# A change to a kernel

A Trainium2 kernel in raw Bass. Each change is traced through the code before it is run; then its result is given, and at the end why.

## The inputs

The reference program's inputs, by name, type and shape:

~~~text
x: float32 [12500, 256]
src: int32 [200000]
dst: int32 [200000]
edge_weight1: float32 [200000, 1]
L0_gnn_Wq: float32 [256, 256]
L0_gnn_Wk: float32 [256, 256]
L0_gnn_Wv: float32 [256, 256]
L0_gnn_Wp: float32 [256, 256]
L0_gnn_bp: float32 [256]
L0_gnn_ln1_g: float32 [256]
L0_gnn_ln1_b: float32 [256]
L0_gnn_ln2_g: float32 [256]
L0_gnn_ln2_b: float32 [256]
L0_gnn_W1: float32 [256, 1024]
L0_gnn_b1: float32 [1024]
L0_gnn_W2: float32 [1024, 256]
L0_gnn_b2: float32 [256]
L1_gnn_W_lin: float32 [256, 256]
L1_gnn_b_lin: float32 [256]
L1_gnn_W_gat: float32 [256, 256]
L1_gnn_attn_l: float32 [8, 32]
L1_gnn_attn_r: float32 [8, 32]
L1_gnn_gat_bias: float32 [256]
~~~

## The kernel

This version passes the check below. Parts that the changes do not touch are left out, as marked.

~~~python
from contextlib import ExitStack
import concourse.bass as bass
from concourse import mybir
F32 = mybir.dt.float32
I32 = mybir.dt.int32
ALU = mybir.AluOpType
ACT = mybir.ActivationFunctionType
AXX = mybir.AxisListType.X
P = 128
N, D, H, E = 12500, 256, 8, 200000
HD = D // H
FFN = 4 * D
FC = FFN // P
NT = -(-N // P)
NPAD = NT * P
SPAN = 2 * P
NSPAN = -(-E // SPAN)
ST = 8
CH = 2 * ST
RW = CH + 1
NB = -(-(NSPAN + NT) // ST)
NS = NB * ST
LC = -(-NSPAN // P)
HV = H * (HD + 1)
KVW = D + HV
FTW = HV + H
BIG = 1.0e30
EPS = 1e-5
NOWHERE = 1 << 20
RING = (2, 4)
assert NB % 2 == 0 and NB >= 6 and NS > NSPAN + NT - 1
class Chain:
    def __init__(self, eng, sem, per):
        self.eng, self.sem, self.per, self.k, self.n = eng, sem, per, 0, 0
    def start(self, n):
        self.k, self.n = 0, n
    def did(self, ins):
        ins.then_inc(self.sem, 1)
        self.k += 1
    def sync(self):
        self.eng.wait_ge(self.sem, self.n * self.per + self.k)
    def seq(self, ins):
        self.did(ins)
        self.sync()
# ... lines 45 to 72 stand in the diff
    for t in range(8):
        at(t, t % 4, t // 4)
    with eng.Fori(2, NT // 4) as i:
        for quad in range(4):
            at(4 * i + quad, quad, i)
    for t in range(NT // 4 * 4, NT + 2):
        at(t, t % 4, t // 4)
def m_turns(eng, turn):
    for t in range(6):
        turn(t)
    with eng.Fori(6, NT) as t:
        turn(t)
    for t in range(NT, NT + 4):
        turn(t)
def on(k, t):
    return not isinstance(t, int) or k <= t < NT + k
def wait(eng, sem, count):
    if isinstance(count, int) and count <= 0:
        return
    eng.wait_ge(sem, count)
def build(nc, x, last, edges, Wq, Wk, Wv, Wp, bp, g1, b1n, g2, b2n, W1, b1, W2, b2,
          Wl, bl, Wg, al, ar, gb, out):
    ctx = ExitStack()
    with ctx:
        def sb(name, shape, dt=F32):
            return ctx.enter_context(nc.sbuf_tensor(name, shape, dt))
        def sem(name):
            return ctx.enter_context(nc.semaphore(name))
# ... lines 101 to 105 left out
        ft_tab = dram("ft_tab", (NPAD, FTW))
# ... lines 107 to 114 left out
        tile_of = sb("tile_of", [P, NS])
        same = sb("same", [P, NS])
        tile_row = sb("tile_row", [1, NS], I32)
        endstep = sb("endstep", [1, NT], I32)
        endf = sb("endf", [1, NT])
        last_i = sb("last_i", [P, LC], I32)
        last_t = sb("last_t", [P, LC], I32)
        last_f = sb("last_f", [P, LC])
        last_s = sb("last_s", [P, LC])
        mhalf = sb("mhalf", [P, 1])
        GW = max(RING[0] * CH * KVW, RING[1] * CH * FTW)
# ... lines 126 to 132 stand in the diff
        oh0 = sb("oh0", [P, 2, 2])
        prod = sb("prod", [P, 2, 2, D])
        absd = sb("absd", [P, 2, 4, P])
# ... lines 136 to 144 stand in the diff
        ats = sb("ats", [P, P + 1])
        wa = sb("wa", [P, 1])
        sred = sb("sred", [P, P])
        slk = sb("slk", [P, P])
        S = sb("S", [P, P])
# ... lines 150 to 161 left out
        bank = [ctx.enter_context(nc.psum_tensor(f"bank{i}", [P, 512], F32)) for i in range(8)]
# ... lines 163 to 183 left out
        at_in, at, atT, den = carve(HV), carve(D), carve(D), carve(2 * H)
        y, y2, h1, h1T, gT = carve(D), carve(D), carve(D), carve(D), carve(FFN)
        z, z2, xm, h2, h2T, hlT, xh = [carve(D) for _ in range(7)]
        fo, ero, wtmp = carve(FTW), carve(H), carve(D)
        used[0] = 0
# ... lines 189 to 194 stand in the diff
        cmpe = [ev[:, :, :, :].rearrange("p a k n -> p (a k n)")[:, c * NT:(c + 1) * NT] for c in range(LC)]
        S_ = {}
        for name in """const_made gather_free stats_made setup_loaded path_dve path_pe w_loaded
# ... lines 198 to 200 left out
            m_sxh m_sft m_rdacc m_fo m_xb m_hb m_h1b f_in0 f_in1 f_in2 f_in3 f_dve f_st0 f_st1""".split():
            S_[name] = sem(name)
# ... lines 203 to 212 stand in the diff
        ROW = 4
        M0, M1, M2 = 2, 5, 8
# ... lines 215 to 217 left out
        def hc(ap):
            return ap.rearrange("p (h c) -> p h c", h=H)
# ... lines 220 to 222 left out
        def _(sp):
# ... lines 224 to 226 left out
            def q_load(t, k):
                wait(sp, S_["q_dve"], QN * (t - 3))
                sp.dma_start(xts[k], x[bass.ds(t * P, P), :]).then_inc(S_[f"q_x{k}"], 16)
            def q_store(t, k):
                sp.wait_ge(S_["q_relu"], t + 1)
                sp.dma_start(h_tab[bass.ds(t * P, P), :], hts[k]).then_inc(S_[f"q_st{k}"], 16)
                sp.wait_ge(S_["q_vq"], t + 1)
                sp.wait_ge(S_["q_ka"], 2 * t + 2)
                sp.dma_start(kv_tab[bass.ds(t * P, P), :], kvos[k]).then_inc(S_[f"q_st{k}"], 16)
                sp.dma_start(q_tab[bass.ds(t * P, P), :], qos[k]).then_inc(S_[f"q_st{k}"], 16)
            def q_turn(t, k):
                if not isinstance(t, int) or t + 3 < NT:
                    q_load(t + 3, (k + 3) % 4)
                if not isinstance(t, int) or t >= 2:
# ... lines 241 to 245 left out
            with sp.Fori(1, (NT - 3) // 4) as i:
                for k in range(4):
                    q_turn(4 * i + k, k)
            for t in range((NT - 3) // 4 * 4, NT + 2):
                q_turn(t, t % 4)
# ... lines 251 to 283 stand in the diff
            for w, src in ((w_p, Wp), (w_1, W1), (w_2, W2), (w_l, Wl), (w_ge[:, :, 0:D], Wg)):
                sp.dma_start(w, src.rearrange("(k p) n -> p k n", p=P)).then_inc(S_["m_w"], 16)
# ... lines 286 to 291 left out
            def m_turn(t):
                if not isinstance(t, int) or t < NT:
                    wait(sp, S_["m_rdacc"], t)
                    e = sp.value_load(endstep[0:1, bass.ds(t, 1)], min_val=0, max_val=NS - 1)
                    sp.dma_start(at_in, sums[bass.ds(e * P, P), :]).then_inc(S_["m_acc"], 16)
                    wait(sp, S_["m_hb"], t)
                    sp.dma_start(ht, h_tab[bass.ds(t * P, P), :]).then_inc(S_["m_h"], 16)
                if not isinstance(t, int) or 2 <= t <= NT + 1:
                    wait(sp, S_["m_xb"], t - 2)
                    sp.dma_start(xt, x[bass.ds((t - 2) * P, P), :]).then_inc(S_["m_x"], 16)
                if not isinstance(t, int) or t >= 4:
                    u = t - 4
                    sp.wait_ge(S_["m_dve3"], u + 1)
                    sp.dma_start(xh_tab[bass.ds(u * P, P), :], xh).then_inc(S_["m_sxh"], 16)
                    sp.wait_ge(S_["m_fo"], 3 * u + 3)
                    sp.dma_start(ft_tab[bass.ds(u * P, P), :], fo).then_inc(S_["m_sft"], 16)
                    sp.dma_start(er_tab[bass.ds(u * P, P), :], ero).then_inc(S_["m_sft"], 16)
            m_turns(sp, m_turn)
            sp.wait_ge(S_["m_sxh"], 16 * NT)
            sp.wait_ge(S_["m_sft"], 32 * NT)
            edge_phase(1)
            sp.dma_start(v_gb, gb.partition_broadcast(P)).then_inc(S_["m_w"], 16)
            def f_load(t, k):
                wait(sp, S_["f_dve"], FIN * (t - 3))
                e = sp.value_load(endstep[0:1, bass.ds(t, 1)], min_val=0, max_val=NS - 1)
                sp.dma_start(fin_in[k], sums[bass.ds(e * P, P), :]).then_inc(S_[f"f_in{k}"], 16)
                sp.dma_start(fin_xh[k], xh_tab[bass.ds(t * P, P), :]).then_inc(S_[f"f_in{k}"], 16)
            def f_turn(t, k):
# ... lines 320 to 323 left out
                sp.dma_start(out[bass.ds(t * P, rows), :], fin_o[k % 2][0:rows, :]).then_inc(S_[f"f_st{k % 2}"], 16)
# ... lines 325 to 333 left out
            for par in range(2):
                sp.wait_ge(S_[f"f_st{par}"], 16 * (NT // 2))
        @block.gpsimd
        def _(pool):
# ... lines 338 to 342 left out
            pool.affine_select(out=ident[:, :], in_=ident[:, :], compare_op=ALU.not_equal, fill=1.0,
# ... lines 344 to 355 left out
            with pool.Fori(0, NT) as t:
                rstd(0, S_["q_rstd"], 2 * t, S_["q_rstd"])
            def edge_phase(layer):
# ... lines 359 to 378 stand in the diff
                if on(2, t):
                    pool.wait_ge(S_["m_dve1"], M1 * (t - 2) + M1)
                    wait(pool, S_["m_dve2"], M2 * (t - 3) + 1)
                    pool.tensor_tensor(h1b, h1, v_b2, ALU.add).then_inc(S_["m_h1b"], 1)
                for k, stage in ((2, 3), (3, 3), (1, 1)):
                    if on(stage, t):
                        rstd(k, S_[f"m_var{k}"], t - stage, S_[f"m_rs{k}"])
                if on(2, t):
                    pool.wait_ge(S_["m_x"], 16 * (t - 1))
                    wait(pool, S_["m_dve2"], M2 * (t - 3) + 5)
                    pool.tensor_tensor(xb, xt, v_b2n, ALU.add).then_inc(S_["m_xb"], 1)
                if on(0, t):
                    pool.wait_ge(S_["m_h"], 16 * (t + 1))
# ... lines 392 to 397 stand in the diff
            def copy(o, i_, s):
                act.activation(o, i_, ACT.Copy).then_inc(s, 1)
            act.wait_ge(S_["const_made"], 7)
            def q_turn(t, slots, laps):
                a, b, c = slots
                if not isinstance(t, int) or t < NT:
# ... lines 404 to 406 left out
                if not isinstance(t, int) or 1 <= t <= NT:
# ... lines 408 to 410 left out
                if not isinstance(t, int) or t >= 2:
                    act.wait_ge(S_["q_mm"], t - 1)
                    wait(act, S_[f"q_st{c}"], 48 * laps[2])
                    copy(kvos[c][:, 0:D], bank[2 + c % 2][:, 0:D], S_["q_ka"])
                    act.activation(qos[c], bank[2 + c % 2][:, D:2 * D], ACT.Copy,
# ... lines 416 to 473 stand in the diff
                act.dma_start(sums[bass.ds((B.n * ST + s) * P, P), :],
# ... lines 475 to 516 stand in the diff
                if on(2, t):
                    act.wait_ge(S_["m_tr1"], t - 1)
                    copy(h1T, bank[4][:, 0:D], S_["m_cp1"])
                if on(4, t):
                    u = t - 4
                    act.wait_ge(S_["m_mm3"], u + 1)
                    wait(act, S_["m_sft"], 32 * u)
                    copy(hv(fo[:, 0:HV])[:, :, 0:HD], hv(bank[7][:, 0:D]), S_["m_fo"])
                    copy(fo[:, HV:FTW], bank[7][:, D:D + H], S_["m_fo"])
                    copy(ero, bank[7][:, D + H:D + 2 * H], S_["m_fo"])
                if on(2, t):
                    u = t - 2
                    for f in range(FC):
                        if f % 4 == 0:
                            act.wait_ge(S_["m_w1"], 2 * u + f // 4 + 1)
                        act.activation(gT[:, f * P:(f + 1) * P], bank[2 + f // 4][:, (f % 4) * P:(f % 4 + 1) * P],
                                       ACT.Gelu, bias=v_b1[:, f:f + 1]).then_inc(S_["m_gelu"], 1)
# ... lines 534 to 536 left out
                if on(3, t):
# ... lines 538 to 541 left out
                    for c in range(2):
                        act.activation(hlT[:, c * P:(c + 1) * P], bank[6][:, c * P:(c + 1) * P], ACT.Identity,
                                       bias=v_bl[:, c:c + 1]).then_inc(S_["m_cp3"], 1)
# ... lines 545 to 547 left out
        def _(pe):
# ... lines 549 to 554 left out
            half = NS // 2
# ... lines 556 to 562 left out
            def q_turn(t, slots, laps):
                _, b, c = slots
                if not isinstance(t, int) or 1 <= t <= NT:
# ... lines 566 to 569 left out
                if not isinstance(t, int) or t >= 2:
# ... lines 571 to 577 left out
                    m.then_inc(S_["q_mm"], 1)
# ... lines 579 to 590 stand in the diff
                elif s == 0:
                    wait(pe, E_["smade"], B.c - 1)
                for k in range(2):
# ... lines 594 to 596 left out
                    else:
                        c = 2 * s + k
                        m = mm(bank[2 + B.par][:, c * H:(c + 1) * H], a, qs[:, s, 0:H])
# ... lines 600 to 617 stand in the diff
            def columns(B):
                pe.wait_ge(E_["xy_cp"], 2 * B.c + 2)
                mm(bank[7][:, 384:385], xy[0:1, 0, :], ones[0:1, 0:1])
# ... lines 621 to 668 stand in the diff
            def m_turn(t):
# ... lines 670 to 676 left out
                if on(2, t):
                    pe.wait_ge(S_["m_dve1"], M1 * (t - 2) + M1)
                    turned(4, 0, h1, S_["m_tr1"])
                if on(4, t):
# ... lines 681 to 720 left out
        def _(dve):
# ... lines 722 to 736 left out
            for c in range(LC):
                V.tensor_scalar(cmp_[c], steps[:, :], last_s[:, c:c + 1], None,
                                ALU.is_gt).then_inc(S_["path_pe"], 1)
# ... lines 740 to 742 left out
            half = NS // 2
# ... lines 744 to 751 left out
            V.tensor_copy(tile_row[:, :], tile_of[0:1, :]).then_inc(S_["path_dve"], 1)
            cq = Chain(dve, S_["q_dve"], QN)
            def q_turn(t, slots, laps):
                if not isinstance(t, int) or t < NT:
# ... lines 756 to 762 left out
                    V.tensor_scalar(vr[:, 0:1], mv[:, 0, 1:2], EPS, None, ALU.add).then_inc(S_["q_rstd"], 1)
                    dve.wait_ge(S_["q_rstd"], 2 * t + 2)
                    cq.did(V.tensor_scalar(qns[a], xts[a], mv[:, 0, 0:1], vr[:, 1:2],
                                           ALU.subtract, ALU.mult))
                    cq.end()
                if not isinstance(t, int) or t >= 2:
# ... lines 769 to 771 left out
                    V.tensor_copy(hv(kvos[c][:, D:KVW])[:, :, 0:HD],
# ... lines 773 to 826 stand in the diff
                    dve.wait_ge(E_["sadd"], 2 * B.n + 2)
                V.tensor_tensor(hc(S[:, :]), hc((sred, slk)[layer][:, :]),
                                bm[:, B.quad, :].unsqueeze(1).to_broadcast([P, H, CH]),
                                ALU.add).then_inc(E_["smade"], 1)
# ... lines 831 to 837 stand in the diff
            def leaky(B):
                dve.wait_ge(E_["sadd"], 2 * B.n + 1)
                V.scalar_tensor_tensor(slk[:, :], sred[:, :], 0.2, sred[:, :],
                                       ALU.mult, ALU.max).then_inc(E_["sadd"], 1)
# ... lines 842 to 848 stand in the diff
                                     ALU.add, ALU.max).then_inc(E_["scan_a"], 1)
            def row_scans(B):
# ... lines 851 to 859 stand in the diff
                r.seq(V.tensor_tensor_scan(Y[0:1, n:0:-1], w_[:, n:0:-1], f_[:, n:0:-1], -BIG,
                                           ALU.add, ALU.max))
# ... lines 862 to 864 left out
                r.did(V.tensor_copy(l_[:, 0:n].rearrange("p (h c) -> p h c", c=RW)[:, :, 0], u_[:, :, CH]))
# ... lines 866 to 872 stand in the diff
                V.tensor_tensor_scan(scan2[:, P:0:-1], ats[:, P:0:-1], scan1[:, P - 1::-1],
# ... lines 874 to 880 stand in the diff
                dve.wait_ge(E_["r_mm"], B.c + 1)
                dve.wait_ge(E_["oh0_made"], 2 * B.c + 2)
                V.tensor_scalar(rm[:, B.par, :], bank[7][:, 392:392 + H], oh0[:, B.par, 0:1],
# ... lines 884 to 901 stand in the diff
                                val.rearrange("p k (h w) -> p k h w", h=H),
                                hc(ex[:, B.par, :])[:, :, 2 * s:2 * s + 2].rearrange("p h k -> p k h")
                                .unsqueeze(3).to_broadcast([P, 2, H, HD + 1]),
                                ALU.mult).then_inc(E_["ev_made"], 1)
            def add(layer, B, s):
                dve.wait_ge(E_["agg"], B.c * ST + s + 1)
                if s:
                    prev = acc[:, B.par, s - 1, :]
                    dve.wait_ge(E_["accd"], B.c * ST + s)
# ... lines 911 to 973 stand in the diff
            c1.start(0)
            c1.seq(V.memset(fo[:, 0:HV], 1.0))
            for c in range(2):
                for k, v in enumerate((v_al, v_ar)):
                    c1.seq(V.tensor_tensor(wtmp, w_ge[:, c, 0:D], v, ALU.mult))
                    c1.seq(V.tensor_reduce(w_ge[:, c, D + k * H:D + (k + 1) * H], hv(wtmp), AXX, ALU.add))
            dve.sem_inc(S_["m_wge"], 1)
            def stats(ch, k, src):
# ... lines 982 to 984 left out
                V.tensor_scalar(vr[:, 2 * k:2 * k + 1], mv[:, k, 1:2], EPS, None, ALU.add).then_inc(S_[f"m_var{k}"], 1)
            def centre(ch, k, src, g, dst):
                ch.seq(V.scalar_tensor_tensor(dst, src, mv[:, k, 0:1], g, ALU.subtract, ALU.mult))
            def scale(ch, k, src, b, dst, n):
                dve.wait_ge(S_[f"m_rs{k}"], n + 1)
                ch.seq(V.scalar_tensor_tensor(dst, src, vr[:, 2 * k + 1:2 * k + 2], b, ALU.mult, ALU.add))
            def m_turn(t):
                if on(0, t):
# ... lines 993 to 998 left out
                    V.tensor_tensor(hv(at), hv(at_in)[:, :, 0:HD],
                                    den[:, H:2 * H].unsqueeze(2).to_broadcast([P, H, HD]),
                                    ALU.mult).then_inc(S_["m_rdacc"], 1)
# ... lines 1002 to 1011 left out
                if on(4, t):
                    dve.wait_ge(S_["m_tr3"], t - 3)
                    wait(dve, S_["m_sxh"], 16 * (t - 4))
                    V.tensor_tensor(xh, bank[5][:, D:2 * D], xm, ALU.add).then_inc(S_["m_dve3"], 1)
# ... lines 1016 to 1044 left out
            def f_turn(t, k, lap):
                par = k % 2
                cf.start(t)
                dve.wait_ge(S_[f"f_in{k}"], 32 * (lap + 1))
                wait(dve, S_[f"f_st{par}"], 16 * (2 * lap + k // 2))
# ... lines 1050 to 1068 left out
def kernel(**inputs):
# ... lines 1070 to 1077 left out
    dst = np.concatenate([a["dst"], i32(pad, NPAD - 1), i32(SPAN, NOWHERE)])
    prev = np.concatenate([i32(1, -1), dst[:-1]])
    bias = np.concatenate([a["edge_weight1"].reshape(-1).view(np.int32), i32(pad + SPAN, 0)])
# ... lines 1081 to 1091 left out
~~~

## The check

Each version is built for the chip and then run in the instruction-level simulator with its race detector on. The run must end, and the outputs must be finite and agree with the reference within bounds. A version can fail by a data race, a semaphore race, a deadlock, NaN or inf, wrong values, a read of memory that it has not written, or a refusal by the build. The simulator fills memory that was never written with NaN and refuses most reads of bytes that still belong to an earlier tile.

## Change 1, to the kernel above

~~~diff
--- before.py
+++ after.py
@@ -45,28 +45,15 @@
     def end(self):
         assert self.k == self.per, (self.k, self.per)
 class Blk:
-    def __init__(self, n, quad, lap, layer):
-        self.n, self.quad, self.lap, self.layer = n, quad, lap, layer
-        self.c = n + layer * NB
-        self.par, self.half = quad % 2, lap * 2 + quad // 2
-        self.slot, self.glap = (self.par, self.half) if RING[layer] == 2 else (quad, lap)
-    def next(self):
-        return Blk(self.n + 1, (self.quad + 1) % 4, self.lap + (self.quad + 1) // 4, self.layer)
-    def prev(self):
-        return Blk(self.n - 1, (self.quad - 1) % 4, self.lap - (1 if self.quad == 0 else 0), self.layer)
-def live(B):
-    return not isinstance(B.n, int) or 0 <= B.n < NB
+    def __init__(self, n, layer):
+        self.n, self.layer, self.c = n, layer, n + layer * NB
+        self.par, self.quad, self.half = n % 2, n % 4, n // 2
+        self.slot, self.glap = n % RING[layer], n // RING[layer]
+        self.live = 0 <= n < NB
+    def on(self, k):
+        return Blk(self.n + k, self.layer)
 def step_at(B, s):
-    while s < 0:
-        B, s = B.prev(), s + ST
-    while s >= ST:
-        B, s = B.next(), s - ST
-    return B, s
-def blk_at(b, layer):
-    return Blk(b, b % 4, b // 4, layer)
-def blocks(eng, layer, turn):
-    for b in range(NB + 2):
-        turn(blk_at(b, layer))
+    return B.on(s // ST), s % ST
 def tiles(eng, turn):
     def at(t, quad, lap):
         turn(t, [(quad - k) % 4 for k in range(3)], [lap - (quad < k) for k in range(3)])
@@ -126,7 +113,7 @@
         Gf = sb("Gf", [P, GW])[:, :]
         rows = [[Gf[:, k * CH * w:(k + 1) * CH * w].rearrange("p (c w) -> p c w", c=CH) for k in range(n)]
                 for n, w in ((RING[0], KVW), (RING[1], FTW))]
-        ef = sb("ef", [P, 4, CH, 4], I32)
+        ef = sb("ef", [P, NB, CH, 4], I32)
         qs = sb("qs", [P, ST, D])
         oh = sb("oh", [P, 4, CH, P])
         oht = sb("oht", [P, 2, 4, P])
@@ -136,9 +123,6 @@
         ev = sb("ev", [P, 4, 2, HV])
         acc = sb("acc", [P, 2, ST, HV])
         accr = sb("accr", [P, HV])
-        dloc = sb("dloc", [P, 4, CH])
-        samec = sb("samec", [P, 2, ST])
-        lk = sb("lk", [P, 4, CH])
         mt = sb("mt", [P, 2, CH])
         bm = sb("bm", [P, 4, CH])
         arep = sb("arep", [P, P])
@@ -189,6 +173,7 @@
         v_gb = carve(D)
         fin_in, fin_xh = [[carve(w) for _ in range(4)] for w in (HV, D)]
         fin_a, fin_o, fin_d = [[carve(w) for _ in range(2)] for w in (D, D, 2 * H)]
+        dloc, lk = [ef[:, :, :, k].bitcast(F32) for k in (1, 2)]
         ohf = oh[:, :, :, :].rearrange("p a c n -> p (a c n)")
         accf = acc[:, :, :, :].rearrange("p a s n -> p (a s n)")
         cmp_ = [(ohf if c < 4 else accf)[:, (c % 4) * NS:(c % 4 + 1) * NS] for c in range(LC)]
@@ -203,10 +188,10 @@
         E_ = {}
         for name in """dloc_made lk_made mt_made mt2_made bm_made arep_made pat ats_made ohd oh_made oht_tr
             oht_cp oh0_made qexp prodd redd sadd smade s_tr scan_a rows_mm rows_cp row xy_cp cols_mm scan_b rx_made
-            r_exp r_mm rm_made m_tr dmade ex_made ev_made agg accd resc samec_made init0 init1""".split():
+            r_exp r_mm rm_made m_tr dmade ex_made ev_made agg accd resc init0 init1""".split():
             E_[name] = sem(name)
         qld = [sem(f"qld{s}") for s in range(ST)]
-        efl = [[sem(f"efl{layer}{k}") for k in range(4)] for layer in range(2)]
+        efl = [sem(f"efl{k}") for k in range(4)]
         acs = [[sem(f"acs{layer}{p}") for p in range(2)] for layer in range(2)]
         gat = [[[sem(f"gat{p}_{s}") for s in range(ST)] for p in range(2)],
                [[sem(f"gath{k}")] for k in range(RING[1])]]
@@ -251,33 +236,28 @@
             for k in range(4):
                 sp.wait_ge(S_[f"q_st{k}"], 48 * len(range(k, NT, 4)))
             sp.wait_ge(S_["path_dve"], 1)
-            def q_rows(layer, B, s):
-                t = sp.value_load(tile_row[0:1, bass.ds(B.n * ST + s, 1)], min_val=0, max_val=NT - 1)
+            def tile(B, s):
+                return sp.value_load(tile_row[0:1, bass.ds(B.n * ST + s, 1)], min_val=0, max_val=NT - 1)
+            def q_rows(layer, B, s, t):
                 tab, w = (q_tab, D) if layer == 0 else (er_tab, H)
                 wait(sp, E_["qexp"], (B.c - 1) * ST + s + 1)
                 sp.dma_start(qs[:, s, 0:w], tab[bass.ds(t * P, P), :]).then_inc(qld[s], 16)
-            def edge_rows(layer, B, s):
-                step = B.n * ST + s
-                t = sp.value_load(tile_row[0:1, bass.ds(step, 1)], min_val=0, max_val=NT - 1)
-                m = nc.s_assert_within(sp.snap(step - t), 0, NSPAN,
+            def edge_rows(B, s, t):
+                m = nc.s_assert_within(sp.snap(B.n * ST + s - t), 0, NSPAN,
                                        skip_runtime_bounds_check_because="step = span + tile")
-                if s == 0:
-                    wait(sp, E_["smade"], B.c - 3)
-                sp.dma_start(ef[:, B.quad, 2 * s:2 * s + 2, :],
+                sp.dma_start(ef[:, B.n, 2 * s:2 * s + 2, :],
                              edges[bass.ds(m * P, P), :].rearrange("p (k f) -> p k f", f=4)
-                             ).then_inc(efl[layer][B.quad], 16)
+                             ).then_inc(efl[B.quad], 16)
             def edge_phase(layer):
-                def turn(B):
-                    ahead = B.next().next()
+                for b in range(2 if layer == 0 else 0):
                     for s in range(ST):
-                        if live(B):
-                            q_rows(layer, B, s)
-                        if live(ahead):
-                            edge_rows(layer, ahead, s)
-                for b in range(2):
+                        edge_rows(Blk(b, 0), s, tile(Blk(b, 0), s))
+                for b in range(NB):
+                    B, ahead = Blk(b, layer), Blk(b + 2, layer)
                     for s in range(ST):
-                        edge_rows(layer, blk_at(b, layer), s)
-                blocks(sp, layer, turn)
+                        q_rows(layer, B, s, tile(B, s))
+                        if layer == 0 and ahead.live:
+                            edge_rows(ahead, s, tile(ahead, s))
                 for par in range(2):
                     sp.wait_ge(acs[layer][par], 16 * ST * (NB // 2))
             edge_phase(0)
@@ -359,20 +339,22 @@
                 tab = (kv_tab, ft_tab)[layer]
                 ring = RING[layer]
                 def turn(B):
-                    if not live(B):
+                    if not B.live:
                         return
-                    pool.wait_ge(efl[layer][B.quad], 16 * ST * (B.lap + 1))
+                    if layer == 0:
+                        pool.wait_ge(efl[B.quad], 16 * ST * (B.n // 4 + 1))
                     for c in range(CH):
-                        if c % 2 == 0 and not (isinstance(B.n, int) and B.n < ring):
+                        if c % 2 == 0 and B.n >= ring:
                             pool.wait_ge(E_["ev_made"], (B.c - ring) * ST + c // 2 + 1)
                             pool.sem_inc(S_["gather_free"], 1)
                         elif c == 0:
                             pool.sem_inc(S_["gather_free"], 1)
                         pool.indirect_dma_start(
                             out=rows[layer][B.slot][:, c, :], out_offset=None, in_=tab,
-                            in_offset=bass.IndirectOffsetOnAxis(ap=ef[:, B.quad, c, 0:1], axis=0),
+                            in_offset=bass.IndirectOffsetOnAxis(ap=ef[:, B.n, c, 0:1], axis=0),
                         ).then_inc(gat[layer][B.slot][c // 2 if layer == 0 else 0], 16)
-                blocks(pool, layer, turn)
+                for b in range(NB + 2):
+                    turn(Blk(b, layer))
             edge_phase(0)
             pool.wait_ge(S_["m_w"], 16 * 15)
             def m_turn(t):
@@ -392,6 +374,8 @@
                     wait(pool, S_["m_dve1"], M1 * (t - 1) + 1)
                     pool.tensor_tensor(hb, ht, v_bp, ALU.add).then_inc(S_["m_hb"], 1)
             m_turns(pool, m_turn)
+            pool.wait_ge(S_["m_sxh"], 16 * NT)
+            pool.wait_ge(S_["m_sft"], 32 * NT)
             edge_phase(1)
         @block.scalar
         def _(act):
@@ -416,58 +400,47 @@
                                    scale=float(HD) ** -0.5).then_inc(S_["q_ka"], 1)
             tiles(act, q_turn)
             def distances(B, g):
-                n = B.c * 4 + g
-                act.wait_ge(E_["dloc_made"], B.c + 1)
-                wait(act, E_["oh_made"], n - 1)
+                if B.layer == 0 and g == 0:
+                    act.wait_ge(E_["dloc_made"], B.n + 1)
                 for k in range(4):
                     act.activation(absd[:, g % 2, k, :], lane[:, :], ACT.Abs, scale=-1.0,
-                                   bias=dloc[:, B.quad, 4 * g + k:4 * g + k + 1]).then_inc(E_["ohd"], 1)
+                                   bias=dloc[:, B.n, 4 * g + k:4 * g + k + 1]).then_inc(E_["ohd"], 1)
             def onehots(B, g):
-                n = B.c * 4 + g
-                wait(act, E_["agg"], (B.c - 4) * ST + 2 * g + 2)
-                act.wait_ge(E_["ohd"], 4 * n + 4)
+                act.wait_ge(E_["ohd"], 16 * B.c + 4 * g + 4)
                 act.activation(oh[:, B.quad, 4 * g:4 * g + 4, :].rearrange("p c n -> p (c n)"),
                                absd[:, g % 2, :, :].rearrange("p c n -> p (c n)"), ACT.Relu, scale=-1.0,
                                bias=ones[:, 0:1]).then_inc(E_["oh_made"], 1)
             def turned(B, g):
                 act.wait_ge(E_["oht_tr"], B.c * 4 + g + 1)
-                wait(act, E_["qexp"], B.c * ST + 2 * g - 2)
                 if g == 2:
                     act.wait_ge(E_["oh0_made"], 2 * B.c + 2)
                 copy(oht[:, g % 2, :, :].rearrange("p c n -> p (c n)"), bank[g % 2][:, :], E_["oht_cp"])
             def first_node(B):
                 act.wait_ge(E_["oht_cp"], B.c * 4 + 1)
-                wait(act, E_["rm_made"], B.c - 1)
                 copy(oh0[:, B.par, 0:1], oht[:, 0, 0, 0:1], E_["oh0_made"])
                 act.activation(oh0[:, B.par, 1:2], oht[:, 0, 0, 0:1], ACT.Identity, scale=-1.0,
                                bias=ones[:, 0:1]).then_inc(E_["oh0_made"], 1)
             def links(B):
                 act.wait_ge(E_["pat"], B.c + 1)
-                wait(act, E_["scan_b"], 2 * B.c)
-                wait(act, E_["rows_mm"], B.c)
                 act.activation(ats[:, 0:P], bank[7][:, 0:P], ACT.Copy,
                                accum_out=wa[:, 0:1]).then_inc(E_["ats_made"], 1)
             def row_values(B):
                 act.wait_ge(E_["rows_mm"], B.c + 1)
-                wait(act, E_["row"], ROW * B.c)
                 copy(wlf[0:1, :, 1:].rearrange("p q (h c) -> p q h c", c=RW)[:, :, :, 0:CH],
                      bank[7][0:1, 0:3 * P].rearrange("p (q h c) -> p q h c", q=3, c=CH), E_["rows_cp"])
             def entering(B):
                 act.wait_ge(E_["row"], ROW * B.c + 2)
-                wait(act, E_["cols_mm"], B.c)
                 copy(xy[0:1, 0, :].rearrange("p (h c) -> p h c", c=CH),
                      U[0:1, 0:H * RW].rearrange("p (h c) -> p h c", c=RW)[:, :, 0:CH], E_["xy_cp"])
                 copy(xy[0:1, 1, :].rearrange("p (h c) -> p h c", c=CH),
                      Y[0:1, 1:].rearrange("p (h c) -> p h c", c=RW)[:, :, 1:RW], E_["xy_cp"])
             def rescale(B):
                 act.wait_ge(E_["row"], ROW * B.c + 3)
-                wait(act, E_["r_mm"], B.c)
                 act.activation(rx[:, :], ct[:, :], ACT.Relu).then_inc(E_["rx_made"], 1)
                 act.wait_ge(E_["rx_made"], B.c + 1)
                 act.activation(rexp[:, :], rx[:, :], ACT.Exp, scale=-1.0).then_inc(E_["r_exp"], 1)
             def weights(B):
                 act.wait_ge(E_["dmade"], B.c + 1)
-                wait(act, E_["ev_made"], (B.c - 1) * ST)
                 act.activation(ex[:, B.par, :], df[:, :], ACT.Exp).then_inc(E_["ex_made"], 1)
             def sum_store(layer, B, s):
                 act.wait_ge(E_["accd"], B.c * ST + s + 1)
@@ -475,42 +448,43 @@
                               acc[:, B.par, s, :]).then_inc(acs[layer][B.par], 16)
             def edge_phase(layer):
                 def turn(B):
-                    A = B.prev()
+                    A = B.on(-1)
                     for s in range(ST):
-                        if s == 1 and live(A):
+                        if s == 1 and A.live:
                             row_values(A)
-                        if s == 2 and live(A):
+                        if s == 2 and A.live:
                             rescale(A)
-                        if s == 6 and live(B):
+                        if s == 6 and B.live:
                             links(B)
-                            if live(B.next()):
-                                first_node(B.next())
+                            if B.on(1).live:
+                                first_node(B.on(1))
                         if s % 2 == 0:
                             C, r = step_at(B, s + 4)
-                            if live(C):
+                            if C.live:
                                 turned(C, r // 2)
                             C, r = step_at(B, s + 6)
-                            if live(C):
+                            if C.live:
                                 distances(C, r // 2)
                         else:
                             C, r = step_at(B, s + 5)
-                            if live(C):
+                            if C.live:
                                 onehots(C, r // 2)
                         C, r = step_at(B, s - 14)
-                        if live(C):
+                        if C.live:
                             sum_store(layer, C, r)
-                        if s == 1 and live(A):
+                        if s == 1 and A.live:
                             entering(A)
-                        if s == 3 and live(A):
+                        if s == 3 and A.live:
                             weights(A)
-                z = blk_at(0, layer)
+                z = Blk(0, layer)
                 for g in range(3):
                     distances(z, g)
                     onehots(z, g)
                 for g in range(2):
                     turned(z, g)
                 first_node(z)
-                blocks(act, layer, turn)
+                for b in range(NB + 2):
+                    turn(Blk(b, layer))
             edge_phase(0)
             act.wait_ge(S_["m_w"], 16 * 15)
             def m_turn(t):
@@ -579,12 +553,12 @@
             tiles(pe, q_turn)
             def turns(B, g):
                 pe.wait_ge(E_["oh_made"], B.c * 4 + g + 1)
-                wait(pe, E_["oht_cp"], B.c * 4 + g - 1)
                 for k in range(4):
                     m = tr(bank[g % 2][:, k * P:(k + 1) * P], oh[:, B.quad, 4 * g + k, :])
                 m.then_inc(E_["oht_tr"], 1)
             def spread(layer, B, s):
-                pe.wait_ge(E_["oht_cp"], B.c * 4 + s // 2 + 1)
+                if s % 2 == 0:
+                    pe.wait_ge(E_["oht_cp"], B.c * 4 + s // 2 + 1)
                 pe.wait_ge(qld[s], 16 * (B.c + 1))
                 if layer == 0:
                     wait(pe, E_["prodd"], B.c * ST + s - 1)
@@ -600,18 +574,14 @@
                 m.then_inc(E_["qexp"], 1)
             def agg(B, s):
                 pe.wait_ge(E_["ev_made"], B.c * ST + s + 1)
-                wait(pe, E_["accd"], B.c * ST + s - 1)
                 o = bank[4 + s % 2][:, 0:HV]
                 mm(o, oh[:, B.quad, 2 * s, :], ev[:, s % 4, 0, :], True, False)
                 mm(o, oh[:, B.quad, 2 * s + 1, :], ev[:, s % 4, 1, :], False, True).then_inc(E_["agg"], 1)
             def scores_turned(B):
                 pe.wait_ge(E_["smade"], B.c + 1)
-                wait(pe, E_["dmade"], B.c)
                 tr(bank[6][:, 1:P + 1], S[:, :]).then_inc(E_["s_tr"], 1)
             def row_values(B):
                 pe.wait_ge(E_["scan_a"], 2 * B.c + 2)
-                pe.wait_ge(E_["ats_made"], B.c + 1)
-                wait(pe, E_["rm_made"], B.c)
                 for q, v in enumerate((wa[:, 0:1], scan1[:, P - 1:P], scan2[:, 0:1])):
                     m = mm(bank[7][0:1, q * P:(q + 1) * P], v, ident[:, :])
                 m.then_inc(E_["rows_mm"], 1)
@@ -621,48 +591,46 @@
                 mm(bank[7][:, 385:386], xy[0:1, 1, :], ones[0:1, 0:1]).then_inc(E_["cols_mm"], 1)
             def maxima_turned(B):
                 pe.wait_ge(E_["scan_b"], 2 * B.c + 2)
-                wait(pe, E_["dmade"], B.c)
                 tr(bank[6][:, 2 * P:3 * P], scan2[:, 1:P + 1]).then_inc(E_["m_tr"], 1)
             def rescale(B):
                 pe.wait_ge(E_["r_exp"], B.c + 1)
-                pe.wait_ge(E_["scan_b"], 2 * B.c + 2)
                 mm(bank[7][:, 392:392 + H], ones[0:1, :], rexp[0:1, :]).then_inc(E_["r_mm"], 1)
             def links_turned(B):
                 pe.wait_ge(E_["arep_made"], B.c + 1)
-                wait(pe, E_["rm_made"], B.c)
                 tr(bank[7][:, 0:P], arep[:, :]).then_inc(E_["pat"], 1)
             def edge_phase(layer):
                 def turn(B):
-                    A = B.prev()
+                    A = B.on(-1)
                     for s in range(ST):
-                        if s == 0 and live(A):
+                        if s == 0 and A.live:
                             scores_turned(A)
                         if s % 2 == 0:
                             C, r = step_at(B, s + 4)
-                            if live(C):
+                            if C.live:
                                 turns(C, r // 2)
                         C, r = step_at(B, s + 2)
-                        if live(C):
+                        if C.live:
                             spread(layer, C, r)
                         C, r = step_at(B, s - 12)
-                        if live(C):
+                        if C.live:
                             agg(C, r)
-                        if s == 0 and live(A):
+                        if s == 0 and A.live:
                             row_values(A)
-                        if s == 1 and live(A):
+                        if s == 1 and A.live:
                             columns(A)
-                        if s == 2 and live(A):
+                        if s == 2 and A.live:
                             maxima_turned(A)
-                        if s == 3 and live(A):
+                        if s == 3 and A.live:
                             rescale(A)
-                        if s == 5 and live(B):
+                        if s == 5 and B.live:
                             links_turned(B)
-                z = blk_at(0, layer)
+                z = Blk(0, layer)
                 for g in range(2):
                     turns(z, g)
                 for s in range(2):
                     spread(layer, z, s)
-                blocks(pe, layer, turn)
+                for b in range(NB + 2):
+                    turn(Blk(b, layer))
             edge_phase(0)
             pe.wait_ge(S_["m_w"], 16 * 15)
             pe.wait_ge(S_["m_wge"], 1)
@@ -773,54 +741,51 @@
                                   hv(bank[4 + c % 2][:, 0:D])).then_inc(S_["q_vq"], 1)
             tiles(dve, q_turn)
             def places(B):
-                dve.wait_ge(efl[B.layer][B.quad], 16 * ST * (B.lap + 1))
-                wait(dve, E_["oh_made"], 4 * (B.c - 3))
-                dst = ef[:, B.quad, :, 1]
+                dve.wait_ge(efl[B.quad], 16 * ST * (B.n // 4 + 1))
+                dst = ef[:, B.n, :, 1]
+                V.tensor_tensor(lk[:, B.n, :], dst, ef[:, B.n, :, 2], ALU.not_equal).then_inc(E_["lk_made"], 1)
                 V.scalar_tensor_tensor(
-                    dloc[:, B.quad, :].rearrange("p (s k) -> p s k", k=2),
-                    tile_of[:, bass.ds(B.n * ST, ST)].unsqueeze(2).to_broadcast([P, ST, 2]), -float(P),
+                    dloc[:, B.n, :].rearrange("p (s k) -> p s k", k=2),
+                    tile_of[:, B.n * ST:(B.n + 1) * ST].unsqueeze(2).to_broadcast([P, ST, 2]), -float(P),
                     dst.rearrange("p (s k) -> p s k", k=2), ALU.mult, ALU.add).then_inc(E_["dloc_made"], 1)
-                V.tensor_tensor(lk[:, B.quad, :], dst, ef[:, B.quad, :, 2],
-                                ALU.not_equal).then_inc(E_["lk_made"], 1)
             def outside(B):
-                dve.wait_ge(E_["dloc_made"], B.c + 1)
-                V.scalar_tensor_tensor(mt[:, 0, :], dloc[:, B.quad, :], -float(P - 1), dloc[:, B.quad, :],
+                if B.layer == 0:
+                    dve.wait_ge(E_["dloc_made"], B.n + 1)
+                if 1 <= B.n <= 2:
+                    dve.wait_ge(E_["bm_made"], B.c)
+                V.scalar_tensor_tensor(mt[:, 0, :], dloc[:, B.n, :], -float(P - 1), dloc[:, B.n, :],
                                        ALU.add, ALU.mult).then_inc(E_["mt_made"], 1)
-            def outside_or_not(B):
+            def mask(layer, B):
                 dve.wait_ge(E_["mt_made"], B.c + 1)
-                V.tensor_scalar(mt[:, 1, :], mt[:, 0, :], 0.0, -BIG, ALU.is_gt,
-                                ALU.mult).then_inc(E_["mt2_made"], 1)
-            def bias_and_mask(layer, B):
-                dve.wait_ge(E_["mt2_made"], B.c + 1)
                 if layer == 0:
-                    V.tensor_tensor(bm[:, B.quad, :], mt[:, 1, :], ef[:, B.quad, :, 3].bitcast(F32),
-                                    ALU.add).then_inc(E_["bm_made"], 1)
+                    V.tensor_scalar(mt[:, 1, :], mt[:, 0, :], 0.0, -BIG, ALU.is_gt,
+                                    ALU.mult).then_inc(E_["mt2_made"], 1)
                 else:
-                    V.tensor_copy(bm[:, B.quad, :], mt[:, 1, :]).then_inc(E_["bm_made"], 1)
+                    V.tensor_scalar(bm[:, B.quad, :], mt[:, 0, :], 0.0, -BIG, ALU.is_gt,
+                                    ALU.mult).then_inc(E_["bm_made"], 1)
+            def bias(B):
+                dve.wait_ge(E_["mt2_made"], B.n + 1)
+                V.tensor_tensor(bm[:, B.quad, :], mt[:, 1, :], ef[:, B.n, :, 3].bitcast(F32),
+                                ALU.add).then_inc(E_["bm_made"], 1)
             def links(B):
-                dve.wait_ge(E_["lk_made"], B.c + 1)
-                wait(dve, E_["pat"], B.c)
-                V.tensor_scalar(hc(arep[:, :]), lk[:, B.quad, :].unsqueeze(1).to_broadcast([P, H, CH]),
+                if B.layer == 0:
+                    dve.wait_ge(E_["lk_made"], B.n + 1)
+                V.tensor_scalar(hc(arep[:, :]), lk[:, B.n, :].unsqueeze(1).to_broadcast([P, H, CH]),
                                 -BIG, None, ALU.mult).then_inc(E_["arep_made"], 1)
             def product(B, s):
                 u = B.c * ST + s
                 dve.wait_ge(gat[0][B.slot][s], 32 * (B.glap + 1))
                 dve.wait_ge(E_["qexp"], u + 1)
-                wait(dve, E_["redd"], u - 1)
                 V.tensor_tensor(prod[:, s % 2, :, :], rows[0][B.slot][:, 2 * s:2 * s + 2, 0:D],
                                 bank[2 + s % 2][:, :].rearrange("p (k n) -> p k n", k=2),
                                 ALU.mult).then_inc(E_["prodd"], 1)
             def reduce(B, s):
-                if s == 0:
-                    wait(dve, E_["smade"], B.c)
                 dve.wait_ge(E_["prodd"], B.c * ST + s + 1)
                 V.tensor_reduce(hc(sred[:, :])[:, :, 2 * s:2 * s + 2].rearrange("p h c -> p c h"),
                                 prod[:, s % 2, :, :].rearrange("p k (h w) -> p k h w", h=H), AXX,
                                 ALU.add).then_inc(E_["redd"], 1)
             def scores(layer, B):
                 dve.wait_ge(E_["bm_made"], B.c + 1)
-                wait(dve, E_["s_tr"], B.c)
-                wait(dve, E_["dmade"], B.c)
                 if layer == 0:
                     dve.wait_ge(E_["redd"], B.c * ST + ST)
                 else:
@@ -831,7 +796,6 @@
             def el_er(B):
                 dve.wait_ge(gat[1][B.slot][0], 16 * CH * (B.glap + 1))
                 dve.wait_ge(E_["qexp"], B.c * ST + ST)
-                wait(dve, E_["smade"], B.c)
                 V.tensor_tensor(hc(sred[:, :]), rows[1][B.slot][:, :, HV:FTW].rearrange("p c h -> p h c"),
                                 bank[2 + B.par][:, 0:P].rearrange("p (c h) -> p h c", h=H),
                                 ALU.add).then_inc(E_["sadd"], 1)
@@ -842,7 +806,6 @@
             def chunk_scans(B):
                 dve.wait_ge(E_["s_tr"], B.c + 1)
                 dve.wait_ge(E_["ats_made"], B.c + 1)
-                wait(dve, E_["m_tr"], B.c)
                 V.tensor_tensor_scan(scan1[:, :], ats[:, 0:P], bank[6][:, 1:P + 1], -BIG,
                                      ALU.add, ALU.max).then_inc(E_["scan_a"], 1)
                 V.tensor_tensor_scan(scan2[:, P::-1], ats[:, P::-1], bank[6][:, P::-1], -BIG,
@@ -851,9 +814,6 @@
                 r = Chain(dve, E_["row"], ROW)
                 r.start(B.c)
                 dve.wait_ge(E_["rows_cp"], B.c + 1)
-                wait(dve, E_["xy_cp"], 2 * B.c)
-                wait(dve, E_["row"], ROW * B.c)
-                wait(dve, E_["rx_made"], B.c)
                 w_, l_, f_ = [wlf[0:1, q, :] for q in range(3)]
                 n = H * RW
                 r.did(V.tensor_tensor_scan(U[0:1, 0:n], w_[:, 0:n], l_[:, 0:n], -BIG, ALU.add, ALU.max))
@@ -866,7 +826,6 @@
                 r.end()
             def whole_scans(B):
                 dve.wait_ge(E_["cols_mm"], B.c + 1)
-                wait(dve, E_["rows_mm"], B.c + 1)
                 V.tensor_tensor_scan(scan1[:, :], ats[:, 0:P], bank[6][:, 1:P + 1], bank[7][:, 384:385],
                                      ALU.add, ALU.max).then_inc(E_["scan_b"], 1)
                 dve.wait_ge(E_["scan_b"], 2 * B.c + 1)
@@ -874,7 +833,6 @@
                                      bank[7][:, 385:386], ALU.add, ALU.max).then_inc(E_["scan_b"], 1)
             def below_maximum(B):
                 dve.wait_ge(E_["m_tr"], B.c + 1)
-                wait(dve, E_["ex_made"], B.c)
                 V.tensor_tensor(df[:, :], S[:, :], bank[6][:, 2 * P:3 * P],
                                 ALU.subtract).then_inc(E_["dmade"], 1)
             def rescale(B):
@@ -884,18 +842,14 @@
                                 oh0[:, B.par, 1:2], ALU.mult, ALU.add).then_inc(E_["rm_made"], 1)
             def rescaled(B):
                 dve.wait_ge(E_["rm_made"], B.c + 1)
-                if not (isinstance(B.n, int) and B.n == 0):
+                if B.n:
                     dve.wait_ge(E_["accd"], B.c * ST)
                 V.tensor_tensor(hv(accr[:, :]), hv(acc[:, 1 - B.par, ST - 1, :]),
                                 rm[:, B.par, :].unsqueeze(2).to_broadcast([P, H, HD + 1]),
                                 ALU.mult).then_inc(E_["resc"], 1)
-            def sames(B):
-                wait(dve, E_["accd"], (B.c - 1) * ST)
-                V.tensor_copy(samec[:, B.par, :], same[:, bass.ds(B.n * ST, ST)]).then_inc(E_["samec_made"], 1)
             def weigh(layer, B, s):
                 if s == 0:
                     dve.wait_ge(E_["ex_made"], B.c + 1)
-                wait(dve, E_["agg"], B.c * ST + s - 3)
                 val = rows[0][B.slot][:, 2 * s:2 * s + 2, KVW - HV:KVW] if layer == 0 else \
                     rows[1][B.slot][:, 2 * s:2 * s + 2, 0:HV]
                 V.tensor_tensor(ev[:, s % 4, :, :].rearrange("p k (h w) -> p k h w", h=H),
@@ -911,63 +865,64 @@
                 else:
                     prev = accr[:, :]
                     dve.wait_ge(E_["resc"], B.c + 1)
-                    dve.wait_ge(E_["samec_made"], B.c + 1)
                     wait(dve, acs[layer][B.par], 16 * ST * B.half)
-                V.scalar_tensor_tensor(acc[:, B.par, s, :], prev, samec[:, B.par, s:s + 1], bank[4 + s % 2][:, 0:HV],
+                V.scalar_tensor_tensor(acc[:, B.par, s, :], prev, same[:, B.n * ST + s:B.n * ST + s + 1], bank[4 + s % 2][:, 0:HV],
                                        ALU.mult, ALU.add).then_inc(E_["accd"], 1)
             def edge_phase(layer):
                 def turn(B):
-                    A, C = B.prev(), B.next().next()
+                    A, C = B.on(-1), B.on(2)
                     for s in range(ST):
                         V_, v = step_at(B, s - 12)
                         W_, w = step_at(B, s - 13)
-                        if live(B):
+                        if B.live:
                             if layer == 0:
                                 product(B, s)
                             elif s == 7:
                                 el_er(B)
-                        if s == 3 and live(A):
+                        if s == 3 and A.live:
                             below_maximum(A)
-                        if s == 5 and live(A):
+                        if s == 5 and A.live:
                             rescaled(A)
-                        if live(V_):
+                        if V_.live:
                             weigh(layer, V_, v)
-                        if s == 0 and live(A):
+                        if s == 0 and A.live:
                             chunk_scans(A)
-                        if s == 2 and live(A):
+                        if s == 2 and A.live:
                             whole_scans(A)
-                        if s == 4 and live(A):
+                        if s == 4 and A.live:
                             rescale(A)
-                            sames(A)
-                        if s == 4 and live(B):
+                        if s == 4 and B.live:
                             links(B)
-                        if live(B):
+                        if B.live:
                             if layer == 0:
                                 reduce(B, s)
                             elif s == 7:
                                 leaky(B)
-                        if s == 1 and live(A):
+                        if s == 1 and A.live:
                             row_scans(A)
-                        if live(C):
-                            if s == 4:
+                        if C.live:
+                            if s == 4 and layer == 0:
                                 places(C)
                             if s == 5:
                                 outside(C)
                             if s == 6:
-                                outside_or_not(C)
-                            if s == 7:
-                                bias_and_mask(layer, C)
-                        if live(W_):
+                                mask(layer, C)
+                            if s == 7 and layer == 0:
+                                bias(C)
+                        if W_.live:
                             add(layer, W_, w)
-                        if s == 7 and live(B):
+                        if s == 7 and B.live:
                             scores(layer, B)
                 for b in range(2):
-                    z = blk_at(b, layer)
-                    places(z)
+                    z = Blk(b, layer)
+                    if layer == 0:
+                        places(z)
                     outside(z)
-                    outside_or_not(z)
-                    bias_and_mask(layer, z)
-                blocks(dve, layer, turn)
+                    mask(layer, z)
+                    if layer == 0:
+                        bias(z)
+                for b in range(NB + 2):
+                    turn(Blk(b, layer))
             edge_phase(0)
             dve.wait_ge(S_["m_w"], 16 * 15)
             c1 = Chain(dve, E_["init1"], 99)
~~~

### Trace

1. Hunks in order.
- `Blk`, `step_at`: quad, par, half, slot and glap come from a plain n, and `live` is an attribute.
- `ef` becomes `[P, NB, CH, 4]`. The buffers `dloc`, `lk` and `samec` go; `dloc` and `lk` become F32 views of `ef` fields 1 and 2.
- Semaphores: `samec_made` goes, and `efl` becomes four, not eight.
- SP: edges are loaded in layer 0 only, and the `smade` gate is gone.
- Pool: `efl` wait in layer 0 only; new `m_sxh`/`m_sft` waits before layer 1.
- ACT, PE: many reuse waits removed; `dloc_made` awaited only in layer 0 at g 0; `oht_cp` only at even s.
- DVE: `places` reordered and in place, `mask`/`bias` split, reuse waits removed, a `bm_made` wait for n 1 and 2, `same` read directly.

2. Index arithmetic. NT = 98, NSPAN = 782, NB = 110, NS = 880. For n = 5 the old form gives quad 1, lap 1, par 1, half 2; the new gives 1, 5//4 = 1, 1, 2. `step_at(B, -13)` gives `on(-2)`, step 3, as the old loop does. Negative n is not live. Closed.

3. Space. `ef` grows from 1024 to 110*16*4*4 = 28160 bytes per partition. Printed large buffers: Gf 69632, oh 32768, acc 16896, ev 8448, qs 8192, prod, absd and oht 4096 each, tile_of, same and tile_row 3520 each. With `ef` that is 186944, against about 208 KiB = 212992. Some 26 KB remain for small tensors, part of whose declarations are left out. The full total cannot be formed; nothing printed reaches the limit.

4. Edge loads without the `smade` gate. Each block has its own `ef` slot, so no reuse. Can block n+4's increments satisfy `efl[quad]` for n? SP issues n+4 in turn n+2 after `qexp` of (n+1, 0). That needs `oht_cp`, `oh_made`, `ohd` and `dloc_made` of n+1, and DVE reached `places(n+1)` after its wait for n. With n = 0 the value is 128 before block 4 adds to it. Pool's wait of 128 is then already met by block 0 alone. Closed.

5. Layer 1 start. Pool's gathers overwrite Gf, where the middle phase may have tiles. The old order came through SP, which waits `m_sxh` 16*NT and `m_sft` 32*NT before loading edges; Pool now waits for the same counts itself. ACT can start `distances` earlier and PE `turns` into banks 0 and 1. ACT's last `fo` copies wait `m_mm3` at NT, downstream of the last tile's earlier stages, and `qs` loads still follow SP's waits. Some bank users there are left out; the printed chain shows no conflict.

6. ACT waits. `absd[g%2]`: `onehots(g-1)` waits `ohd` of `distances(g-1)`, issued after `onehots(g-2)`, so its read is finished. `oh` reuse is four blocks apart, and `sum_store` has waited `accd` of step u-15, past the old steps u-27 and u-26. `oh0`: `first_node(B+1)` follows `links(B)`, which waits `pat`, hence `arep_made`, issued on DVE after `rescale(B-1)`. `oht`: PE issues `turns(g)` after the spreads of group g-2, and the Trainium skill's TensorE page says matmuls complete in program order. `ats`, `wlf`, `xy`, `rexp` and `ex` close through `arep_made` or `dmade`.

7. PE waits. `turns(g)` follows spreads that waited `oht_cp` of g-2. `agg(j)` waits `ev_made` of j; DVE issues `weigh(j)` after `add(j-2)`, so the bank's reader has finished. `rescale` follows `maxima_turned`, which waits `scan_b` 2c+2. Odd `spread` uses the even one's wait. Closed.

8. DVE removals. `product(u)` overwrites `prod[s%2]`, read by `reduce(u-2)`: `reduce(u-1)` waits `prodd` of `product(u-1)`, issued after `reduce(u-2)`. `reduce` at s 0 follows `chunk_scans(A)`, whose `s_tr` wait implies the old `scores` finished. `weigh(j)` follows `add(j-2)`, which waited `agg`. All close.

9. `mask`/`outside` on `mt[:, 0, :]`. In layer 1, `mask(0)` reads it and `outside(1)` writes it as neighbours; `if 1 <= B.n <= 2: dve.wait_ge(E_["bm_made"], B.c)` waits 111, exactly `mask(0)`. n = 2 waits 112. For n = 3, `leaky` has waited `sadd` of an `el_er` issued after `mask(2)`. In layer 0, `bias` waits `mt2_made`. Closed; here a read followed by a write on one engine has its own wait.

10. `places`. First line: `V.tensor_tensor(lk[:, B.n, :], dst, ef[:, B.n, :, 2], ...)` reads fields 1 and 2 and writes field 2. Second: `V.scalar_tensor_tensor(dloc[:, B.n, :]...` reads and writes field 1. Each instruction's own in-place access names the same element for input and output, both 4 bytes wide, so the values are right. Values reach 2^20, exact in fp32.

11. Between the two: is field 1, still an input of the `lk` instruction, ordered before the `dloc` write? For n = 0 the only wait is `efl[0]` at 128, before both. `lk_made` is incremented by the first, and the next wait on it is in `links`, four steps into turn 0. In block 2 the pair is again adjacent. In the old code both only read `dst` and wrote separate buffers, so no such pair existed. No semaphore orders the `lk` read with the `dloc` write. The VectorE page calls the drain a start-to-start gap, not a visibility fence, and bans only the read-after-write explicitly; it does not say that write-after-read is free. It stays open, in the place where step 9 has a wait.

12. Other new accesses. Pool reads `ef[:, n, c, 0:1]` while DVE writes fields 1 and 2: different bytes. `same[:, n*ST+s]` is a legal `[P, 1]` F32 scalar. `links`, `outside` and ACT's bias read the strided views after `lk_made` or `dloc_made`; layer 1 never rewrites them. Closed.

13. Weighing. Slots, counters and most reuse waits hold through later completions. The one unordered pair is in `places`: the `lk` read of `ef` field 1 against the `dloc` write of the same bytes, met at block 0 on every schedule. A strict FIFO engine would likely give right values, so the forecast rests on the race detector treating adjacent same-engine accesses as unordered without a wait. Forecast: a data race there; a pass is the alternative if FIFO order counts for a write after a read.

Verdict before the run: it fails with a data race (chance of passing: 40 in 100).

### Result

The version passed the check. It also gave the right result on a Trainium2 chip.

## Why change 1 passed

A near version failed with a data race:

~~~text
RaceCondition: Single-core race (core 0)
READ(ft_tab) without proper synchronization with prior op WRITE(ft_tab) that updates m_sft to 3088, but this READ only waited on m_sft >= 3040. Both are SDMA packets (numbered per (queue, engine) ring, over the whole run, in the order their producers registered them): prior is packets on HWDGE queue of SP (qSPDynamicHW) engines 0,1,2,3,4,5,6,7,8,9,10,11,12,13,14,15 (#2754 on engine 0); current is packet #1760 on SWDGE queue 0 (qPoolDynamic) engine 5: different DMA queues, and nothing but a waited semaphore orders packets across queues. Remedy: wait the earlier DMA's semaphore before issuing th [cut]
[cut]
~~~

From that version to this one:

~~~diff
--- before.py
+++ after.py
@@ -375,4 +375,6 @@
                     pool.tensor_tensor(hb, ht, v_bp, ALU.add).then_inc(S_["m_hb"], 1)
             m_turns(pool, m_turn)
+            pool.wait_ge(S_["m_sxh"], 16 * NT)
+            pool.wait_ge(S_["m_sft"], 32 * NT)
             edge_phase(1)
         @block.scalar
@@ -750,4 +752,6 @@
                 if B.layer == 0:
                     dve.wait_ge(E_["dloc_made"], B.n + 1)
+                if 1 <= B.n <= 2:
+                    dve.wait_ge(E_["bm_made"], B.c)
                 V.scalar_tensor_tensor(mt[:, 0, :], dloc[:, B.n, :], -float(P - 1), dloc[:, B.n, :],
                                        ALU.add, ALU.mult).then_inc(E_["mt_made"], 1)
~~~

The riskiest place is the start of layer 1 on Pool. Before the change Pool waited `efl[layer][B.quad]`. In layer 1 that semaphore was raised only by edge loads that SP issued after its own `sp.wait_ge(S_["m_sft"], 32 * NT)`. The change loads edges once, so in layer 1 Pool has no `efl` wait left before it gathers from `ft_tab`.

The near version shows the gap. The store of tile u in `ft_tab` brings `m_sft` to 32u + 16, and 3088 is u = 96. Pool's gather was ordered only after 3040 = 32 × 95, likely inherited through ACT's `wait(act, S_["m_sft"], 32 * u)`. Here `pool.wait_ge(S_["m_sft"], 32 * NT)` waits for 3136, the full count. The rule is in the message, for packets on different queues, and in the Trainium skill's DMA page: before issuing a DMA that reads what another wrote, wait on the earlier DMA's completion semaphore. The added `m_sxh` wait is not shown by any run to be needed.

In `places`, the `dloc` write after the `lk` read was accepted, and the chip result was right. The two instructions sit in order on the VectorE queue, which the skill calls strict FIFO, and its drain diagram puts the last input consumed before the next operation issues, though the VectorE page adds that an operation that is not held starts earlier than the drain's end.

The trace in hindsight. Steps 11 and 13 went wrong. Step 11 set the `lk` instruction's read of field 1 against the `dloc` write; it rightly found no semaphore, and left the pair open. Step 13 then assumed that the detector demands one for this pair. Step 11 itself had noted that the VectorE page's warning covers read-after-write and does not say that write-after-read is free; the run accepted this pair.

Step 9's added wait was read as proof that this pair needs one too. The message, as far as it is printed, names only `ft_tab`, and no run is shown with the Pool waits and without the `mt` wait, so that wait proves nothing about need.

Step 5 quoted the right Pool waits but tied them to `Gf`. The table that the gathers read is `tab = (kv_tab, ft_tab)[layer]`, with SP's `ft_tab` stores on another queue; that read and write were not named. The sums in step 3 and the counts 111 and 112 in step 9 are correct.

To carry over. When a load is dropped whose semaphore also carried another engine's wait on DRAM stores, find what now orders the gather from that table and check that it waits for the full count. A write after a read between neighbours on VectorE's in-order queue is not the read-after-write hazard that the skill warns of, but the skill does not say that it is free either, and that the pair in `places` passed does not show that another such pair needs no wait or explicit drain.
